# A change to a kernel

A Trainium2 kernel in raw Bass. Each change is traced through the code before it is run; then its result is given, and at the end why.

## The inputs

The reference program's inputs, by name, type and shape:

~~~text
x: float32 [8, 512, 512]
ctx_1024: float32 [8, 512, 512]
mask_BxS2_bk0: bool [8, 512]
L0_attn_w_qkv: float32 [512, 1536]
L0_attn_b_qkv: float32 [1536]
L0_attn_w_dense: float32 [512, 512]
L0_attn_b_dense: float32 [512]
L0_xattn_Wq: float32 [512, 512]
L0_xattn_bq: float32 [512]
L0_xattn_Wk: float32 [512, 512]
L0_xattn_bk: float32 [512]
L0_xattn_Wv: float32 [512, 512]
L0_xattn_bv: float32 [512]
L0_xattn_Wo: float32 [512, 512]
L0_xattn_bo: float32 [512]
L0_ffn_Wg: float32 [512, 8]
L0_ffn_bg: float32 [8]
L0_ffn_W1: float32 [8, 512, 512]
L0_ffn_b1: float32 [8, 512]
L0_ffn_W2: float32 [8, 512, 512]
L0_ffn_b2: float32 [8, 512]
~~~

## The kernel

This version passes the check below. Parts that the changes do not touch are left out, as marked.

~~~python
import concourse.bass as bass
from concourse import mybir
from collections import namedtuple
from contextlib import ExitStack
ALU = mybir.AluOpType
ACT = mybir.ActivationFunctionType
AX_X = mybir.AxisListType.X
F32 = mybir.dt.float32
F32R = mybir.dt.float32r
BF16 = mybir.dt.bfloat16
I32 = mybir.dt.int32
U8 = mybir.dt.uint8
P = 128
B, S, D = 8, 512, 512
H, HD = 16, 32
KT = D // P
NB = S // P
G, J = 4, 4
N_EXPERT = 8
DX = D + 4
# ... lines 21 to 27 stand in the diff
    LAYERS = 2
    NB_ALL = LAYERS * B
    NG = NB_ALL * G
    FIRST_CROSS = B * G
# ... lines 32 to 38 stand in the diff
        return 0 <= b < NB_ALL
    def crosses(b):
        return b >= B
    def is_cross(n):
        return n >= FIRST_CROSS
    def in_groups(n):
        return 0 <= n < NG
    def third(n):
        b, g = divmod(n, G)
        what, of, t = (("v", b, 3), ("wo", b - 1, 1), ("wo", b - 1, 3), ("v", b + 1, 1))[g]
        return (what, of, t) if in_batch(of) and (what, of) != ("wo", NB_ALL - 1) else None
    def fourth(n):
        b, g = divmod(n, G)
        what, of, t = (("wo", b - 1, 0), ("wo", b - 1, 2), ("v", b + 1, 0), ("v", b + 1, 2))[g]
# ... lines 53 to 59 left out
    def finished(n, q):
        if q == 0:
            return unit(n - 1, 3)
        return unit(n, {4: 0, 10: 1, 14: 2}[q]) if q in (4, 10, 14) else None
    def turned_aux(n, q):
        b, g = divmod(n, G)
        if g == 1 and in_batch(b + 1) and crosses(b + 1) and q in (6, 8, 10, 14):
            return ("c", b + 1, min((q - 6) // 2, 3))
        return None
    def turned_s(n, q):
# ... lines 70 to 81 stand in the diff
            return None
        at_step = ({(0, 13): 0, (0, 14): 1, (0, 15): 2, (1, 9): 3} if crosses(b + 1) else
# ... lines 84 to 92 left out
    def normalized(n, q):
        b, g = divmod(n, G)
        if g != 1 or not in_batch(b + 1):
            return None
# ... lines 97 to 126 stand in the diff
              False: ((("x", 3),), (("r", 0), ("r", 2)), (("r", 1), ("r", 3)), (("x", 0),), (("x", 1),), (("x", 2),))}
    load_q = {True: {("r", 0): (3, 4), ("x", 3): (1, 5), ("r", 3): (2, 2), ("c", 0): (3, 3), ("c", 2): (1, 7),
                     ("r", 1): (1, 11), ("c", 1): (3, 5), ("c", 3): (1, 9), ("r", 2): (1, 15),
# ... lines 130 to 136 stand in the diff
    for e in range(RING):
        seq = [(what, b - 1 if what == "r" else b + 1, t) for b in range(-1, NB_ALL + 1) for what, t in shares[crosses(b + 1)][e]]
# ... lines 139 to 145 left out
        for i, key in enumerate(seq):
# ... lines 147 to 151 left out
        for (what, t), (g, q) in load_q[crosses(b + 1)].items():
# ... lines 153 to 168 left out
    with ExitStack() as ctx:
        def sb(nm, shape, dt=F32):
            return ctx.enter_context(nc.sbuf_tensor(f"attn_{nm}", shape, dt))
        def ps(nm, shape):
            return ctx.enter_context(nc.psum_tensor(f"attn_{nm}", shape, F32))
        def sem(nm):
            return ctx.enter_context(nc.semaphore(f"attn_{nm}"))
        W = [sb("w_high", [P, KT, 4, D], F32R), sb("w_low", [P, KT, 4, D], F32R)]
        stack = sb("stack", [P, 2, 2, J, S], F32R)
        xT = [sb("xT_high", [P, KT, S], F32R), sb("xT_low", [P, KT, S], F32R)]
        cT = [sb("cT_high", [P, KT, S], F32R), sb("cT_low", [P, KT, S], F32R)]
        oT = [sb("oT_high", [P, ORING, S], F32R), sb("oT_low", [P, ORING, S], F32R)]
        V = sb("V", [P, VRING, D])
# ... lines 182 to 193 stand in the diff
        ln_const = sb("ln_const", [P, 3, 2])
# ... lines 195 to 202 stand in the diff
        raw_high, raw_done = sem("raw_high"), sem("raw_done")
        const_loaded, const_step = sem("const_loaded"), sem("const_step")
        mask_loaded, mask_ready, mask_stored = sem("mask_loaded"), sem("mask_ready"), sem("mask_stored")
        tri_ready, tri_stored, tri_loaded = sem("tri_ready"), sem("tri_stored"), sem("tri_loaded")
        swap_loaded, swap_high, swap_done = [sem(f"swap_loaded_{i}") for i in range(4)], sem("swap_high"), sem("swap_done")
        swap_copied = sem("swap_copied")
# ... lines 209 to 224 stand in the diff
        in_rows, mid_rows, out_rows, ctx_rows = [a.rearrange("b (t p) d -> b p t d", p=P) for a in (x_in, x_mid, x_out, ctx_in)]
# ... lines 226 to 234 stand in the diff
        N_CONST = 15
        N_STEP = 9
        def wait_unit(eng, u):
            eng.wait_ge(pj_full, unit_at[u] + 1)
        def unit_bank(u):
            return pj[:, bank_at[u][0]]
        def unit_taken(eng, u):
# ... lines 242 to 254 stand in the diff
            e, i = row_at[key]
            eng.wait_ge(rows_loaded[e], 16 * (i + 1))
        def stacked_by(m, j):
            return stacked_by_pool if is_cross(m) and j == POOL_HEAD else stacked[j]
        def wait_head(eng, m, j):
            mine = max(m - FIRST_CROSS, -1)
            masks = 2 * (mine // G) + min(mine % G, 1) + 1 if mine >= 0 else 0
# ... lines 262 to 268 stand in the diff
            return bias[:, int(is_cross(n)), which, n % G:n % G + 1]
        def source(what, b):
            return cT if what != "q" and crosses(b) else xT
        def wait_swap(eng, s, k, done):
            eng.wait_ge(done, swap_no[s, k] + 1)
        block = ctx.enter_context(nc.Block())
        def weight_views(i):
            src, to, of = weights[i]
            raw = raw_buffers[i]
            return src, raw, [to(W[h]) for h in range(2)], of(raw)
        N_SPLIT = 2 * KT + 1
        def split_views(i):
            if i == 2 * KT:
                _, _, to, of = weight_views(KT)
                return KT, to, of
            _, _, to, of = weight_views(i % KT)
            what = slice(0, 2) if i < KT else slice(2, 3)
# ... lines 286 to 299 left out
        def wait_to_stack(eng, m, j):
            unit_taken(eng, ("k", m))
            unit_taken(eng, ("q", m))
            if m >= 2:
                eng.wait_ge(st_full, Q * (m - 2) + J * (NB - 1) + j + 1)
        @block.sync
        def _(sp):
            def load_row(key):
                what, b, t = key
                old = row_before[key]
                if old:
# ... lines 311 to 317 stand in the diff
                if what == "tri":
                    sp.dma_start(row_block(key)[:, 0:S // 2], scratch_tri).then_inc(loaded, 16)
                elif what == "bias":
                    sp.dma_start(row_block(key), b_out.partition_broadcast(P)).then_inc(loaded, 16)
                elif what == "c":
                    sp.dma_start(row_block(key), ctx_rows[b - B][:, t]).then_inc(loaded, 16)
# ... lines 324 to 338 left out
            for i in range(len(weights)):
                src, raw, _, _ = weight_views(i)
                sp.dma_start(raw_dst(raw, src), src).then_inc(raw_loaded[i], 16)
            load_biases(nc, sp, bias, const_loaded)
            sp.wait_ge(tri_stored, 16)
            sp.dma_start(cT[1][:, 0, S // 2:S].bitcast(F32), scratch_tri).then_inc(tri_loaded, 16)
            for n, q in steps:
                m, j = n + 2, q - J * (NB - 1)
# ... lines 347 to 352 stand in the diff
                for key in load_at.get((n, q), ()):
                    if key not in early:
                        load_row(key)
                if q == 7 and 1 <= n <= 4:
                    sp.dma_start(scratch_w[n - 1], cross_weights[n - 1]).then_inc(swap_copied, 16)
# ... lines 358 to 368 left out
        def _(pool):
            pool.memset(tri_f32.bitcast(BF16), 0.0).then_inc(tri_ready, 1)
            pool.wait_ge(tri_ready, 1)
            pool.affine_select(out=tri_f32.bitcast(BF16), in_=tri_f32.bitcast(BF16), compare_op=ALU.is_ge, fill=LOWEST, base=S - P,
                               pattern=[[-1, S]], channel_multiplier=1).then_inc(tri_ready, 1)
# ... lines 374 to 380 stand in the diff
            pool.affine_select(out=ident[:], in_=ident[:], compare_op=ALU.not_equal, fill=1.0, base=0,
                               pattern=[[-1, P]], channel_multiplier=1).then_inc(const_step, 1)
            pool.dma_start(mask_u8.bitcast(I32), mask_in).then_inc(mask_loaded, 16)
            def layernorm_scale(b, half):
# ... lines 385 to 389 left out
                pool.wait_ge(ln_ready, 4 * i + 2)
                pool.tensor_tensor(nmr[:, c], mv[:, c, 0], rstd[:, c], ALU.mult).then_inc(ln_ready, 1)
                pool.wait_ge(ln_ready, 4 * i + 3)
                pool.tensor_tensor(nmr[:, c], nmr[:, c], ln_const[:, 2], ALU.mult).then_inc(ln_ready, 1)
            def mask_diagonal(n, kb, half):
                pool.wait_ge(exp_done, Q * n + J * kb + 2 * half + 2)
# ... lines 396 to 413 stand in the diff
                    pool.wait_ge(biased[t], 16 * b)
                to = (out_rows[b - B] if crosses(b) else mid_rows[b])[:, t]
                pool.dma_start(to, (b_out if crosses(b) else b_mid).partition_broadcast(P), accum_op=ALU.add).then_inc(biased[t], 16)
            for half in range(2):
# ... lines 418 to 424 stand in the diff
            pool.tensor_scalar(mask_f32, mask_u8, LOWEST, None, ALU.mult).then_inc(mask_ready, 1)
            pool.wait_ge(mask_ready, 1)
            pool.dma_start(scratch_mask, mask_f32).then_inc(mask_stored, 16)
            pool.wait_ge(mask_stored, 16)
            pool.sem_inc(const_step, 1)
            for n, q in steps:
                if q % J >= 2 and in_groups(n) and not is_cross(n):
                    mask_diagonal(n, q // J, q % J - 2)
# ... lines 433 to 441 stand in the diff
                if scaled(n, q):
                    layernorm_scale(*scaled(n, q))
        @block.scalar
        def _(act):
# ... lines 446 to 450 left out
            def normalize(b, t):
                to = row_block(("x", b, t))
                act.wait_ge(ln_ready, 4 * (2 * b + t // 2 + 1))
                act.activation(to, to, ACT.Identity, scale=rstd[:, t:t + 1], bias=nmr[:, t:t + 1]).then_inc(xn_ready, 1)
            def high_of_rows(key):
                what, b, t = key
# ... lines 457 to 459 left out
                to = (cT if what == "c" else xT)[0]
                act.copy(to[:, :, t * P:(t + 1) * P], turned_bank(key)).then_inc(high_done, 1)
            def high_of_qk(u):
                which, m = "qk".index(u[0]), u[1]
                if m >= 1 and u[0] == "k":
                    for j in range(J):
                        wait_head(act, m - 1, j)
# ... lines 467 to 511 stand in the diff
                act.copy(W[0][:, k, s], W[1][:, k, s].bitcast(F32)).then_inc(swap_high, 1)
            for t in range(NB):
                normalize(0, t)
            for n, q in steps:
                if (n, q) == (-3, 14):
                    high_of_weights(0)
                if (n, q) == (-2, 1):
                    for i in range(1, N_SPLIT):
                        high_of_weights(i)
                    act.wait_ge(const_loaded, 16 * N_CONST)
                if (n, q) == (-1, 0):
# ... lines 523 to 553 stand in the diff
        def _(dve):
            def low_of_weights(i):
                dve.wait_ge(raw_high, i + 1)
                _, (high, low), raw = split_views(i)
                dve.tensor_tensor(low, raw, high.bitcast(F32), ALU.subtract).then_inc(raw_done, 1)
            def row_stats(b, t):
# ... lines 560 to 563 left out
                dve.bn_stats(stats[:, t], row_block(("x", b, t))).then_inc(ln_stats, 1)
                dve.wait_ge(ln_stats, 2 * i + 1)
                dve.bn_aggr(mv[:, t], stats[:, t]).then_inc(ln_stats, 1)
            def low_of_rows(key):
                what, b, t = key
                dve.wait_ge(high_done, hi_at[key] + 1)
# ... lines 570 to 578 stand in the diff
                dve.scalar_tensor_tensor(out=stage[:, 3 * which], in0=unit_bank(u), scalar=bias_of(m, which),
                                         in1=stage_f32[:, 1 + which], op0=ALU.add,
# ... lines 581 to 623 stand in the diff
                to = row_block(("r", LAST, t))
                wait_row(dve, ("r", LAST, t))
                wait_row(dve, BIAS_AT)
                dve.tensor_tensor(to, to, row_block(BIAS_AT), ALU.add).then_inc(last_biased, 1)
            def add_last_rows(t):
                to = row_block(("r", LAST, t))
# ... lines 630 to 632 left out
            def add_rows(u):
                _, b, t = u
                to = row_block(("r", b, t))
# ... lines 636 to 646 left out
            for n, q in steps:
                if (n, q) == (-3, 15):
                    low_of_weights(0)
                if (n, q) == (-2, 1):
                    for i in range(1, 2 * KT):
                        low_of_weights(i)
# ... lines 653 to 660 stand in the diff
                    for key in found[:1]:
# ... lines 662 to 664 left out
                        low_of_rows(t)
# ... lines 666 to 687 stand in the diff
                    row_stats(*measured(n, q))
                before = divmod(Q * n + q - 1, Q)
                if before in swap_at:
                    low_of_swap(*swap_at[before])
                if n == NG - 1 and q >= NB * (J - 1):
                    add_last_bias(q - NB * (J - 1))
            for t in range(NB):
# ... lines 695 to 723 stand in the diff
                if k == 0:
                    i, nth = bank_at[u]
                    if nth >= 1:
                        pe.wait_ge(pj_free[i], nth)
# ... lines 728 to 736 left out
                for i, (x, y) in enumerate(SPLIT):
# ... lines 738 to 745 left out
                    else:
                        _, b, t = u
                        if i == 0:
                            pe.wait_ge(oT_ready, G * b + k + 1)
                        op = pe.matmul(bank, oT[x][:, (G * b + k) % ORING, t * P:(t + 1) * P], W[y][:, k, 3],
                                       start=start, stop=stop)
                if k == KT - 1:
# ... lines 753 to 784 stand in the diff
                if not is_cross(n):
                    pe.wait_ge(masked, 2 * (NB * n + kb + 1))
                for j in range(J):
                    cols = slice((g * J + j) * HD, (g * J + j + 1) * HD)
# ... lines 789 to 810 stand in the diff
                for i, (x, y) in enumerate(SPLIT):
                    op = pe.matmul(last_bank[t], oT[x][:, (G * LAST + k) % ORING, t * P:(t + 1) * P], W[y][:, k, 3],
                                   start=k == 0 and i == 0, stop=k == KT - 1 and i == len(SPLIT) - 1)
                if k == KT - 1:
# ... lines 815 to 821 stand in the diff
                    scores_T(n, q // J, q % J)
                for key in found[:1]:
# ... lines 824 to 827 left out
                    chunk(u, k)
# ... lines 829 to 835 stand in the diff
                            turn(t)
                for key in found[1:]:
# ... lines 838 to 840 left out
                if q % J == 0:
# ... lines 842 to 849 stand in the diff
                last_chunk(t, KT - 1)
def expert_layer(nc, x_in, x_out, Wg, bg, W1, b1, W2, b2):
    N = B * S
    NT = N // P
    E = N_EXPERT
    TOK = 2 * P
    R = TOK // P
    RING, B2_RING = 4, 2
# ... lines 858 to 890 left out
    with ExitStack() as ctx:
        def sb(nm, shape, dt=F32):
            return ctx.enter_context(nc.sbuf_tensor(f"moe_{nm}", shape, dt))
        def ps(nm, shape):
            return ctx.enter_context(nc.psum_tensor(f"moe_{nm}", shape, F32))
        def sem(nm):
            return ctx.enter_context(nc.semaphore(f"moe_{nm}"))
# ... lines 898 to 902 left out
        rows = sb("rows", [P, RING, R, DX])
# ... lines 904 to 912 left out
        ident = sb("ident", [P, P])
# ... lines 914 to 917 left out
        def carve(flat):
            used = [0]
            def take(n, dt=F32):
                words = n if dt in (F32, I32) else (n + 1) // 2
                part = flat[:, used[0]:used[0] + words]
# ... lines 923 to 928 left out
        turned = [free[s // NB][:, (s % NB) * D:(s % NB + 1) * D] for s in range(2 * NB)]
# ... lines 930 to 950 left out
        ones = take(P)
# ... lines 952 to 962 left out
        top, first, total = take(NT), take(NT), take(NT)
# ... lines 964 to 979 left out
        py = ps("py", [P, R, D])
# ... lines 981 to 989 left out
        const_step, const_loaded = sem("const_step"), sem("const_loaded")
# ... lines 991 to 1213 left out
            def normalize(T):
                act.wait_ge(gathered[T.slot], T.landed + 16 * T.R)
                act.sem_inc(waited, 1)
                for r in range(T.R):
                    act.activation(xn[:, r], rows[:, T.slot, r, 0:D], ACT.Identity, scale=rows[:, T.slot, r, D + 1:D + 2],
                                   bias=rows[:, T.slot, r, D + 2:D + 3]).then_inc(normed, 1)
# ... lines 1220 to 1614 left out
def kernel(**inputs):
# ... lines 1616 to 1621 left out
    for name in _INS:
# ... lines 1623 to 1626 left out
        args.append(nc.dram_tensor(f"in_{name}_dram", a.shape, _mybir.dt.from_np(a.dtype), kind="ExternalInput").ap())
    args.append(nc.dram_tensor("out_0_dram", (B, S, D), _mybir.dt.float32, kind="ExternalOutput").ap())
# ... lines 1629 to 1631 left out
~~~

## The check

Each version is built for the chip and then run in the instruction-level simulator with its race detector on. The run must end, and the outputs must be finite and agree with the reference within bounds. A version can fail by a data race, a semaphore race, a deadlock, NaN or inf, wrong values, a read of memory that it has not written, or a refusal by the build. The simulator fills memory that was never written with NaN and refuses most reads of bytes that still belong to an earlier tile. The race detector takes semaphore waits and drains, with what follows from them, as order. Queue order serves between TensorE's matmuls and transposes, except in the row-tile case below; on another engine it does not order a compute instruction's write after an earlier compute instruction's read, whatever the distance. It also counts as data races, when nothing orders them, two engines on one PSUM bank and 32-partition quadrant, reads included; two matmuls from different row tiles of one tiling mode into one bank and quadrant; and two Pool instructions in which different Q7 cores both read or both write the same 16 partitions, the cores being counted from each operand's start partition. A wait on an engine's compute instruction covers its earlier compute instructions. Most reads of SBUF or PSUM bytes last written under another tensor's name are refused, padding included.

## Change 1, to the kernel above

~~~diff
--- before.py
+++ after.py
@@ -21,7 +21,8 @@
 EPS = 1e-5
 LOWEST = -(2.0 ** 100)
 SCALE = float(HD) ** -0.5
-ROW_MASK, ROW_MAX = 96, 97
+ROW_MASK, ROW_LSE = 96, 97
+LARGEST = 2.0 ** 127
 SPLIT = ((0, 0), (0, 1), (1, 0))
 def attention_layers(nc, x_in, x_mid, x_out, ctx_in, mask_in, scratch_mask, scratch_tri, scratch_w,
                      self_weights, cross_weights, load_biases, b_mid, b_out):
@@ -32,7 +33,8 @@
     Q = J * NB
     VRING, ORING = 5, 5
     POOL_HEAD = 3
-    N_SCORES = (2, 1, 1, 2, 1, 1, 2, 1, 1, 2, 1, 1, 0, 0, 0, 0)
+    N_SCORES = (2, 1, 1, 1, 1, 1, 2, 1, 2, 1, 1, 1, 0, 0, 0, 1)
+    AHEAD = 1
     CHUNKS = ((), (0, 1), (2,), (3,), (), (4,), (5,), (6,), (), (7,), (8,), (9,), (), (10, 11), (12, 13), (14, 15))
     steps = [(n, q) for n in range(-G, NG + G) for q in range(Q)]
     def in_batch(b):
@@ -70,12 +72,12 @@
         b, g = divmod(n, G)
         return ("x", b + 1, q - 12) if g == 1 and in_batch(b + 1) and q >= 12 else None
     def scores_of(n, q):
+        if q == Q - 1:
+            return [(n + 2, 0, i) for i in range(AHEAD)] if in_groups(n + 2) else []
         if not in_groups(n + 1):
             return []
-        first = sum(N_SCORES[:q])
+        first = AHEAD + sum(N_SCORES[:q])
         return [(n + 1, i // NB, i % NB) for i in range(first, first + N_SCORES[q])]
-    def adds_before(n):
-        return 6 * n
     def measured(n, q):
         b, g = divmod(n, G)
         if not in_batch(b + 1):
@@ -97,30 +99,32 @@
         t = ({3: 0, 4: 1, 12: 2, 13: 3} if crosses(b + 1) else {3: 0, 4: 1, 5: 2, 6: 3}).get(q)
         return None if t is None or b < 0 else (b + 1, t)
     banks = [[], []]
-    units, aux, s_seq, his = [], [], [], []
+    units, ring, score_seq, turned_seq, his = [], [], [], [], []
     for n, q in steps:
         for u, k in chunks_of(n, q):
             if k == 0:
                 units.append(u)
                 banks[u in (unit(n, 1), unit(n, 3))].append(u)
-        if turned_aux(n, q):
-            aux.append(turned_aux(n, q))
-        if q == 0 and in_groups(n - 1):
-            aux.append(("den", n - 1))
+        found, turned = scores_of(n, q), [t for t in (turned_aux(n, q), turned_s(n, q)) if t]
+        ring += found[:1]
+        if q == Q - 1:
+            ring += turned
         if q == 13 and in_groups(n + 1):
-            aux.append(("mT", n + 1))
-        s_seq += scores_of(n, q)[:1]
-        if turned_s(n, q):
-            s_seq.append(turned_s(n, q))
-        s_seq += scores_of(n, q)[1:]
+            ring.append(("mT", n + 1))
+        if q < Q - 1:
+            ring += turned
+        ring += found[1:]
+        score_seq += found
+        turned_seq += turned
         u = finished(n, q)
         if u and u[0] in ("k", "q"):
             his.append(u)
         his += [t for t in (turned_aux(n, q), turned_s(n, q)) if t]
     unit_at = {u: i for i, u in enumerate(units)}
     bank_at = {u: (i, k) for i in range(2) for k, u in enumerate(banks[i])}
-    aux_at = {key: i for i, key in enumerate(aux)}
-    s_at = {key: i for i, key in enumerate(s_seq)}
+    ring_at = {key: i for i, key in enumerate(ring)}
+    score_at = {key: i for i, key in enumerate(score_seq)}
+    turned_at = {key: i for i, key in enumerate(turned_seq)}
     hi_at = {key: i for i, key in enumerate(his)}
     shares = {True: ((("r", 0), ("x", 3), ("r", 3)), (("c", 0), ("c", 2), ("r", 1)), (("c", 1), ("c", 3), ("r", 2)),
                      (("x", 0),), (("x", 1),), (("x", 2),)),
@@ -130,7 +134,7 @@
                      ("x", 0): (3, 5), ("x", 1): (3, 5), ("x", 2): (3, 5)},
               False: {("x", 0): (3, 5), ("x", 1): (3, 5), ("x", 2): (3, 5), ("x", 3): (3, 5),
                       ("r", 0): (3, 6), ("r", 1): (0, 8), ("r", 2): (1, 8), ("r", 3): (2, 4)}}
-    RING = len(shares[True])
+    RING, BANKS = len(shares[True]), 3
     LAST, SPARE = NB_ALL - 1, RING - 2
     TRI_AT, BIAS_AT = ("tri", B + 1, 0), ("bias", LAST + 1, 0)
     row_at, row_before = {}, {}
@@ -182,12 +186,13 @@
         probs = sb("probs", [P, 3, J, S])
         rows = sb("rows", [P, RING, D])
         stage = sb("stage", [P, 4, S], F32R)
-        o_sb = sb("o_sb", [P, S])
-        rec = sb("rec", [P, S])
         ident = sb("ident", [P, P])
-        ones = sb("ones", [P, HD])
-        m_neg = sb("m_neg", [Q, P], F32R)
+        zero = sb("zero", [P, 1], BF16)
+        lse_rows = sb("lse_rows", [Q, 2, P], F32R)
         m_col = sb("m_col", [P, 2, Q])
+        sum_col = sb("sum_col", [P, 2, Q])
+        log_col = sb("log_col", [P, Q])
+        lse_col = sb("lse_col", [P, Q])
         bias = sb("bias", [P, LAYERS, 3, G])
         stats = sb("stats", [P, NB, 6])
         mv = sb("mv", [P, NB, 2])
@@ -195,8 +200,7 @@
         rstd = sb("rstd", [P, NB])
         nmr = sb("nmr", [P, NB])
         pj = ps("pj", [P, 2, S])
-        extra = ps("extra", [P, S])
-        sS = ps("sS", [P, 2, S])
+        sS = ps("sS", [P, BANKS, S])
         sT = ps("sT", [P, 2, S])
         o_ps = ps("o_ps", [P, S])
         raw_loaded = [sem(f"raw_loaded_{i}") for i in range(KT + 1)]
@@ -209,16 +213,14 @@
         masked = sem("masked")
         rows_loaded = [sem(f"rows_loaded_{i}") for i in range(RING)]
         stacked, stacked_by_pool = [sem(f"stacked_{j}") for j in range(J)], sem("stacked_by_pool")
-        max_ready, max_stacked = sem("max_ready"), sem("max_stacked")
+        measured_max, summed_row = sem("measured_max"), sem("summed_row")
+        logged, lse_ready, lse_split, lse_stacked = sem("logged"), sem("lse_ready"), sem("lse_split"), sem("lse_stacked")
         stored = [sem(f"stored_{t}") for t in range(NB)]
         ln_stats, ln_ready, xn_ready = sem("ln_stats"), sem("ln_ready"), sem("xn_ready")
         pj_full, pj_free, high_done = sem("pj_full"), [sem("pj_free_0"), sem("pj_free_1")], sem("high_done")
-        aux_full, aux_free = sem("aux_full"), sem("aux_free")
-        s_full, s_free = sem("s_full"), sem("s_free")
+        ring_full, turned_free = sem("ring_full"), sem("turned_free")
         st_full, exp_done, pv_done = sem("st_full"), sem("exp_done"), sem("pv_done")
-        added, inverse_done = sem("added"), sem("inverse_done")
-        refined, o_scaled = sem("refined"), sem("o_scaled")
-        o_copied, o_divided, oT_high, oT_ready = sem("o_copied"), sem("o_divided"), sem("oT_high"), sem("oT_ready")
+        oT_high, oT_ready = sem("oT_high"), sem("oT_ready")
         last_full = sem("last_full")
         summed, biased, last_biased = sem("summed"), [sem(f"biased_{t}") for t in range(NB)], sem("last_biased")
         stage_f32, stack_f32 = stage[:].bitcast(F32), stack[:].bitcast(F32)
@@ -226,9 +228,9 @@
         weights = self_weights()
         raw_flat = probs[:].rearrange("p i j s -> p (i j s)")
         raw_buffers = [raw_flat[:, 3 * D * k:3 * D * (k + 1)] for k in range(KT)] + [V[:, 1:VRING].rearrange("p t d -> p (t d)")]
-        mask_f32 = o_sb[0:B, :]
+        mask_f32 = rows[0:B, 2]
         mask_u8 = V[0:B, 0, 0:S // 4].bitcast(U8)
-        tri_f32 = rec[:, 0:S // 2]
+        tri_f32 = rows[:, 1, 0:S // 2]
         tri_at = [flat.bitcast(BF16) for flat in (cT[1][:, 0, S // 2:S], rows[:, RING - 1, 0:S // 2])]
         LAST_CHUNKS = {(NG - 1, q): (i % NB, i // NB) for i, q in enumerate((1, 2, 3, 4, 5, 6, 7, 8, 9, 11, 13, 15))}
         last_bank = [pj[:, 0], pj[:, 1], sS[:, 0], sS[:, 1]]
@@ -242,13 +244,22 @@
             i, k = bank_at[u]
             eng.wait_ge(pj_free[i], k + 1)
         def wait_turned(eng, key):
-            if key[0] == "c":
-                eng.wait_ge(aux_full, aux_at[key] + 1)
+            eng.wait_ge(ring_full, ring_at[key] + 1)
+        def bank_of(key):
+            return sS[:, ring_at[key] % BANKS]
+        def turned_bank(key):
+            return bank_of(key).rearrange("p (k s) -> p k s", k=KT)
+        def ring_taken(eng, key):
+            if key[0] == "mT":
+                eng.wait_ge(lse_split, 2 * key[1] + 2)
+            elif key[0] in ("x", "c"):
+                eng.wait_ge(turned_free, turned_at[key] + 1)
             else:
-                eng.wait_ge(s_full, s_at[key] + 1)
-        def turned_bank(key):
-            bank = extra[:] if key[0] == "c" else sS[:, s_at[key] % 2]
-            return bank.rearrange("p (k s) -> p k s", k=KT)
+                eng.wait_ge(summed_row, score_at[key] + 1)
+        def column(m, j, qb):
+            return slice(NB * j + qb, NB * j + qb + 1)
+        def width_of(m, qb):
+            return S if is_cross(m) else (qb + 1) * P
         def row_block(key):
             return rows[:, row_at[key][0]]
         def wait_row(eng, key):
@@ -262,7 +273,7 @@
             before = FIRST_CROSS if is_cross(m) and j == POOL_HEAD else 0
             eng.wait_ge(stacked_by(m, j), 16 * N_PIECE * (m + 1 - before) + 16 * masks)
         def tile_of(n, kb):
-            return probs[:, (2 * n + (0, 1, 2, 1)[kb]) % 3]
+            return probs[:, (NB * n + kb) % 3]
         def from_q(n, kb):
             return 0 if is_cross(n) else kb * P
         def bias_of(n, which):
@@ -311,7 +322,7 @@
                     if old[0] == "r":
                         sp.wait_ge(stored[old[2]], 16 * (old[1] + 1))
                     elif old[0] == "tri":
-                        sp.wait_ge(s_free, s_at[FIRST_CROSS - 1, J - 1, NB - 1] + 1)
+                        sp.wait_ge(measured_max, Q * FIRST_CROSS)
                     else:
                         wait_turned(sp, old)
                 loaded = rows_loaded[row_at[key][0]]
@@ -347,6 +358,11 @@
                 if j >= 0 and in_groups(m) and not (is_cross(m) and j == POOL_HEAD) and not (m == 0 and j % 2):
                     wait_to_stack(sp, m, j)
                     stack_head(sp, m, j)
+                if q == 14 and in_groups(n + 1):
+                    for part in range(2):
+                        sp.wait_ge(lse_split, 2 * (n + 1) + part + 1)
+                        sp.dma_start(stack_f32[ROW_LSE + part:ROW_LSE + part + 1, (n + 1) % 2, 0].rearrange("o j s -> o (j s)"),
+                                     lse_rows[:, part].bitcast(F32)).then_inc(lse_stacked, 16)
                 u = finished(n - 1, 14) if q == 2 else finished(n, 0) if q == 3 else None
                 if u and u[0] == "wo":
                     store_row(u[1], u[2])
@@ -374,7 +390,7 @@
             pool.wait_ge(tri_ready, 2)
             pool.dma_start(scratch_tri, tri_f32).then_inc(tri_stored, 16)
             pool.memset(ident[:], 0.0).then_inc(const_step, 1)
-            pool.memset(ones[:], -1.0).then_inc(const_step, 1)
+            pool.memset(zero[:], 0.0).then_inc(const_step, 1)
             for i, value in enumerate((EPS, -0.5, -1.0)):
                 pool.memset(ln_const[:, i], value).then_inc(const_step, 1)
             pool.wait_ge(const_step, 5)
@@ -396,18 +412,10 @@
                 diag = tile_of(n, kb)[:, 2 * half:2 * half + 2, kb * P:(kb + 1) * P]
                 pool.affine_select(out=diag, in_=diag, compare_op=ALU.is_ge, fill=0.0, base=0,
                                    pattern=[[0, 2], [1, P]], channel_multiplier=-1).then_inc(masked, 1)
-            def add_probs(n, kb, j0, j1):
-                q0, js = from_q(n, kb), slice(j0, j1)
-                pool.wait_ge(exp_done, Q * n + J * kb + j1)
-                pool.wait_ge(pv_done, NB * n + 1)
-                if not is_cross(n):
-                    pool.wait_ge(masked, 2 * (NB * n + kb) + (j1 + 1) // 2)
-                if kb == 2:
-                    pool.wait_ge(added, adds_before(n) + j1)
-                total = tile_of(n, 0)[:, js, q0:S]
-                pool.tensor_tensor(total, total, tile_of(n, kb)[:, js, q0:S], ALU.add).then_inc(added, 1)
-            adds_at = {False: {6: ((1, 0, 1),), 8: ((1, 1, 2),), 10: ((1, 2, 3),), 11: ((1, 3, 4),), 12: ((2, 0, 2), (2, 2, 4))},
-                       True: {8: ((1, 0, 1), (1, 1, 2), (1, 2, 3), (1, 3, 4)), 12: ((2, 0, 2), (2, 2, 4))}}
+            def normalize(b, t):
+                to = row_block(("x", b, t))
+                pool.wait_ge(ln_ready, 4 * (2 * b + t // 2 + 1))
+                pool.tensor_scalar(to, to, rstd[:, t:t + 1], nmr[:, t:t + 1], ALU.mult, ALU.add).then_inc(xn_ready, 1)
             def add_bias(b, t):
                 pool.wait_ge(stored[t], 16 * (b + 1))
                 if b >= 1:
@@ -418,7 +426,7 @@
                 layernorm_scale(0, half)
             pool.wait_ge(ln_ready, 8)
             pool.wait_ge(const_step, 6)
-            pool.memset(stack_f32[ROW_MASK:ROW_MAX + 1], 1.0).then_inc(const_step, 1)
+            pool.memset(stack_f32[ROW_MASK:ROW_LSE + 2], 1.0).then_inc(const_step, 1)
             pool.wait_ge(const_step, 7)
             pool.memset(stack_f32[ROW_MASK:ROW_MASK + 1, :, 1], 0.0).then_inc(const_step, 1)
             pool.wait_ge(mask_loaded, 16)
@@ -433,9 +441,8 @@
                 if q == Q - 1 and in_groups(n + 2) and is_cross(n + 2):
                     wait_to_stack(pool, n + 2, POOL_HEAD)
                     stack_head(pool, n + 2, POOL_HEAD)
-                if in_groups(n) and q in adds_at[is_cross(n)]:
-                    for part in adds_at[is_cross(n)][q]:
-                        add_probs(n, *part)
+                if normalized(n, q):
+                    normalize(*normalized(n, q))
                 u = finished(n - 1, 14) if q == 6 else finished(n, 0) if q == 7 else None
                 if u and u[0] == "wo" and u[1] != LAST:
                     add_bias(u[1], u[2])
@@ -467,45 +474,29 @@
                 wait_unit(act, u)
                 act.activation(stage[:, 1 + which], unit_bank(u), ACT.Identity,
                                bias=bias_of(m, which)).then_inc(high_done, 1)
-            def copy_v(u):
-                _, b, t = u
-                i = NB * b + t
-                if i >= VRING:
-                    old_b, old_t = divmod(i - VRING, NB)
-                    act.wait_ge(pv_done, NB * (G * old_b + G - 1) + old_t + 1)
-                wait_unit(act, u)
-                act.copy(V[:, i % VRING], unit_bank(u)).then_inc(pj_free[bank_at[u][0]], 1)
             def exponent(n, kb, j):
-                if kb == 0 and n >= 1 and j % 2 == 0:
-                    act.wait_ge(pv_done, NB * (n - 1) + 3)
-                    act.wait_ge(added, adds_before(n - 1) + J + j // 2 + 1)
-                if kb in (1, 2) and n >= 1 and j == 0:
-                    act.wait_ge(aux_full, aux_at["den", n - 1] + 1)
-                if kb == 3:
-                    act.wait_ge(pv_done, NB * n + 2)
-                    act.wait_ge(added, adds_before(n) + j + 1)
+                if j == 0 and NB * n + kb >= 3:
+                    act.wait_ge(pv_done, NB * n + kb - 2)
                 i = Q * n + J * kb + j
                 q0 = from_q(n, kb)
                 act.wait_ge(st_full, i + 1)
                 act.activation(tile_of(n, kb)[:, j, q0:S], sT[:, i % 2, q0:S], ACT.Exp, scale=SCALE).then_inc(exp_done, 1)
-            def copy_output(n):
+            def sum_row(key):
+                m, j, qb = key
+                act.wait_ge(measured_max, score_at[key] + 1)
+                at = bank_of(key)[:, 0:width_of(m, qb)]
+                act.activation(at, at, ACT.Exp, scale=-1.0, bias=m_col[:, m % 2, column(*key)],
+                               accum_out=sum_col[:, m % 2, column(*key)]).then_inc(summed_row, 1)
+            def log_of_sums(m):
+                act.wait_ge(summed_row, Q * (m + 1))
+                if m >= 1:
+                    act.wait_ge(lse_ready, m)
+                act.activation(log_col[:], sum_col[:, m % 2], ACT.Ln).then_inc(logged, 1)
+            def high_of_output(n):
                 act.wait_ge(pv_done, NB * (n + 1))
-                if n >= 1:
-                    act.wait_ge(oT_ready, n)
-                act.copy(o_sb[:], o_ps[:]).then_inc(o_copied, 1)
-            def log_of_sums(n):
-                act.wait_ge(aux_full, aux_at["den", n] + 1)
-                if n >= 1:
-                    act.wait_ge(o_divided, n)
-                act.activation(rec[:], extra[:], ACT.Ln, scale=-1.0).then_inc(inverse_done, 1)
-            def inverse_of_sums(n):
-                act.wait_ge(inverse_done, 2 * n + 1)
-                act.activation(rec[:], rec[:], ACT.Exp, scale=-1.0).then_inc(inverse_done, 1)
-            def high_of_output(n):
-                act.wait_ge(o_divided, n + 1)
                 if n >= ORING:
                     wait_unit(act, ("wo", (n - ORING) // G, NB - 1))
-                act.activation(oT[0][:, n % ORING], o_sb[:], ACT.Identity,
+                act.activation(oT[0][:, n % ORING], o_ps[:], ACT.Identity,
                                bias=bias_of(n, 2)).then_inc(oT_high, 1)
             def high_of_swap(s, k):
                 act.wait_ge(swap_loaded[s], 16)
@@ -523,31 +514,22 @@
                     act.wait_ge(const_step, N_STEP)
                     act.wait_ge(raw_done, N_SPLIT)
                 if q == 0 and in_groups(n - 1):
-                    copy_output(n - 1)
-                    log_of_sums(n - 1)
+                    high_of_output(n - 1)
                 if in_groups(n):
                     exponent(n, q // J, q % J)
-                if q == 0 and in_groups(n - 1):
-                    inverse_of_sums(n - 1)
                 u = finished(n, q)
                 if u and u[0] in ("k", "q"):
                     high_of_qk(u)
-                if u and u[0] == "v":
-                    copy_v(u)
-                if normalized(n, q):
-                    normalize(*normalized(n, q))
+                for key in scores_of(*((n, q - 1) if q else (n - 1, Q - 1))):
+                    sum_row(key)
+                if q == 12 and in_groups(n + 1):
+                    log_of_sums(n + 1)
                 for t in (turned_aux(n, q), turned_s(n, q)):
                     if t:
                         high_of_rows(t)
                 if n == -2 and q in (13, 15):
                     wait_to_stack(act, 0, q - 12)
                     stack_head(act, 0, q - 12)
-                if q == 14 and in_groups(n + 1):
-                    act.wait_ge(max_ready, n + 2)
-                    act.dma_start(stack_f32[ROW_MAX:ROW_MAX + 1, (n + 1) % 2, 0].rearrange("o j s -> o (j s)"),
-                                  m_neg[:].bitcast(F32)).then_inc(max_stacked, 16)
-                if q == (6 if n == NG - 1 else 14 if n % G == 2 else 12) and in_groups(n - 1):
-                    high_of_output(n - 1)
                 if (n, q) in swap_at:
                     high_of_swap(*swap_at[n, q])
         @block.vector
@@ -570,9 +552,9 @@
                 cols = slice(t * P, (t + 1) * P)
                 to = cT if what == "c" else xT
                 if key == ("c", B, 2):
-                    dve.wait_ge(s_free, s_at[FIRST_CROSS - 2, J - 1, NB - 1] + 1)
+                    dve.wait_ge(measured_max, Q * (FIRST_CROSS - 1))
                 dve.tensor_tensor(to[1][:, :, cols], turned_bank(key), to[0][:, :, cols].bitcast(F32),
-                                  ALU.subtract).then_inc(aux_free if what == "c" else s_free, 1)
+                                  ALU.subtract).then_inc(turned_free, 1)
             def low_of_qk(u):
                 which, m = "qk".index(u[0]), u[1]
                 dve.wait_ge(high_done, hi_at[u] + 1)
@@ -581,43 +563,42 @@
                                          op1=ALU.subtract).then_inc(pj_free[bank_at[u][0]], 1)
             def maximum(key):
                 m, j, qb = key
-                k = s_at[key]
-                dve.wait_ge(s_full, k + 1)
-                to = m_col[:, m % 2, NB * j + qb:NB * j + qb + 1]
+                wait_turned(dve, key)
+                width = width_of(m, qb)
+                at = bank_of(key)[:, 0:width]
                 if is_cross(m):
-                    dve.tensor_reduce(to, sS[:, k % 2], AX_X, ALU.max).then_inc(s_free, 1)
+                    mask = zero[:].broadcast_to([P, S])
                 else:
-                    width = (qb + 1) * P
-                    tri = tri_at[m == FIRST_CROSS - 1]
                     if m == FIRST_CROSS - 1:
                         wait_row(dve, TRI_AT)
-                    dve.tensor_tensor_reduce(sS[:, k % 2, 0:width], sS[:, k % 2, 0:width],
-                                             tri[:, S - P - qb * P:S - P - qb * P + width],
-                                             1.0, LOWEST, ALU.add, ALU.max, to).then_inc(s_free, 1)
-            def negate_max(m):
-                dve.wait_ge(aux_full, aux_at["mT", m] + 1)
+                    mask = tri_at[m == FIRST_CROSS - 1][:, S - P - qb * P:S - P - qb * P + width]
+                dve.tensor_tensor_reduce(at, at, mask, -SCALE, LARGEST, ALU.add, ALU.min,
+                                         m_col[:, m % 2, column(*key)]).then_inc(measured_max, 1)
+            def lse(m):
+                dve.wait_ge(logged, m + 1)
                 if m >= 1:
-                    dve.wait_ge(max_stacked, 16 * m)
-                dve.tensor_scalar(m_neg[:], extra[0:Q, 0:P], -1.0, None, ALU.mult).then_inc(max_ready, 1)
-                dve.wait_ge(max_ready, m + 1)
-                dve.sem_inc(aux_free, 1)
-            def residual_of_inverse(n):
-                dve.wait_ge(inverse_done, 2 * n + 2)
-                dve.tensor_tensor(extra[:], extra[:], rec[:], ALU.mult).then_inc(refined, 1)
-            def divide(n):
-                dve.wait_ge(o_copied, n + 1)
-                dve.wait_ge(inverse_done, 2 * n + 2)
-                dve.tensor_tensor(o_sb[:], o_sb[:], rec[:], ALU.mult).then_inc(o_scaled, 1)
-            def refine(n):
-                dve.wait_ge(refined, n + 1)
-                dve.wait_ge(o_scaled, n + 1)
-                dve.scalar_tensor_tensor(out=o_sb[:], in0=extra[:], scalar=2.0, in1=o_sb[:], op0=ALU.add,
-                                         op1=ALU.mult).then_inc(o_divided, 1)
-                dve.wait_ge(o_divided, n + 1)
-                dve.sem_inc(aux_free, 1)
+                    dve.wait_ge(ring_full, ring_at["mT", m - 1] + 1)
+                dve.tensor_tensor(lse_col[:], m_col[:, m % 2], log_col[:], ALU.subtract).then_inc(lse_ready, 1)
+            def split_lse(m):
+                wait_turned(dve, ("mT", m))
+                if m >= 1:
+                    dve.wait_ge(lse_stacked, 2 * 16 * m)
+                at = bank_of(("mT", m))[0:Q, 0:P]
+                dve.tensor_scalar(lse_rows[:, 0], at, 1.0 / SCALE, None, ALU.mult).then_inc(lse_split, 1)
+                dve.wait_ge(lse_split, 2 * m + 1)
+                dve.scalar_tensor_tensor(out=lse_rows[:, 1], in0=at, scalar=1.0 / SCALE, in1=lse_rows[:, 0].bitcast(F32),
+                                         op0=ALU.mult, op1=ALU.subtract).then_inc(lse_split, 1)
+            def copy_v(u):
+                _, b, t = u
+                i = NB * b + t
+                if i >= VRING:
+                    old_b, old_t = divmod(i - VRING, NB)
+                    dve.wait_ge(pv_done, NB * (G * old_b + G - 1) + old_t + 1)
+                wait_unit(dve, u)
+                dve.tensor_copy(V[:, i % VRING], unit_bank(u)).then_inc(pj_free[bank_at[u][0]], 1)
             def low_of_output(n):
                 dve.wait_ge(oT_high, n + 1)
-                dve.scalar_tensor_tensor(out=oT[1][:, n % ORING], in0=o_sb[:], scalar=bias_of(n, 2),
+                dve.scalar_tensor_tensor(out=oT[1][:, n % ORING], in0=o_ps[:], scalar=bias_of(n, 2),
                                          in1=oT[0][:, n % ORING].bitcast(F32), op0=ALU.add,
                                          op1=ALU.subtract).then_inc(oT_ready, 1)
             def add_last_bias(t):
@@ -653,8 +634,11 @@
                     dve.wait_ge(const_loaded, 16 * N_CONST)
                 if (n, q) == (-2, 12):
                     low_of_weights(2 * KT)
+                if (n, q) == (-2, Q - 1):
+                    dve.wait_ge(tri_loaded, 16)
                 if (n, q) == (-1, 0):
-                    dve.wait_ge(tri_loaded, 16)
+                    dve.wait_ge(const_step, N_STEP)
+                    dve.wait_ge(raw_done, N_SPLIT)
                 found = scores_of(n, q)
                 before = (n, q - 1) if q else (n - 1, Q - 1)
                 if n == FIRST_CROSS - 3:
@@ -666,22 +650,20 @@
                 if n != FIRST_CROSS - 3:
                     for key in found[:1]:
                         maximum(key)
-                if q == 2 and in_groups(n - 1):
-                    divide(n - 1)
-                if q == 3 and in_groups(n - 1):
-                    residual_of_inverse(n - 1)
-                if q == 4 and in_groups(n - 1):
-                    refine(n - 1)
+                if q == 1 and in_groups(n - 1):
+                    low_of_output(n - 1)
+                if q == 13 and in_groups(n + 1):
+                    lse(n + 1)
+                u = finished(n, q - 1) if q else None
+                if u and u[0] in ("k", "q"):
+                    low_of_qk(u)
+                if q == 14 and in_groups(n + 1):
+                    split_lse(n + 1)
                 u = finished(n, q)
                 if u and u[0] == "wo":
                     add_rows(u)
-                u = finished(n, q - 1) if q else None
-                if u and u[0] in ("k", "q"):
-                    low_of_qk(u)
-                if q == 13 and in_groups(n + 1):
-                    negate_max(n + 1)
-                if q == (7 if n == NG - 1 else 15 if n % G == 2 else 13) and in_groups(n - 1):
-                    low_of_output(n - 1)
+                if u and u[0] == "v":
+                    copy_v(u)
                 for key in found[1:]:
                     maximum(key)
                 if measured(n, q):
@@ -695,29 +677,22 @@
                 add_last_rows(t)
         @block.tensor
         def _(pe):
-            def begin_aux(key):
-                if aux_at[key] >= 1:
-                    pe.wait_ge(aux_free, aux_at[key])
-            def begin_scores(key):
-                if s_at[key] >= 2:
-                    pe.wait_ge(s_free, s_at[key] - 1)
+            def begin(key):
+                if ring_at[key] >= BANKS:
+                    ring_taken(pe, ring[ring_at[key] - BANKS])
             def turn(key):
                 what, b, t = key
+                begin(key)
                 if what == "c":
-                    begin_aux(key)
                     wait_row(pe, key)
                 else:
-                    begin_scores(key)
                     pe.wait_ge(xn_ready, NB * b + t + 1)
                 src, to = row_block(key), turned_bank(key)
                 for k in range(KT):
                     op = pe.transpose(to[:, k], src[:, k * P:(k + 1) * P], ident[:])
-                op.then_inc(aux_full if what == "c" else s_full, 1)
+                op.then_inc(ring_full, 1)
             def wait_rows_split(what, b):
-                if what == "c":
-                    pe.wait_ge(aux_free, aux_at["c", b, NB - 1] + 1)
-                else:
-                    pe.wait_ge(s_free, s_at["x", b, NB - 1] + 1)
+                pe.wait_ge(turned_free, turned_at[what, b, NB - 1] + 1)
             def chunk(u, k):
                 what = u[0]
                 bank = unit_bank(u)
@@ -753,32 +728,31 @@
                     op.then_inc(pj_full, 1)
             def scores(key):
                 m, j, qb = key
-                k = s_at[key]
                 if qb == 0:
                     wait_head(pe, m, j)
-                begin_scores(key)
+                begin(key)
                 width = S if is_cross(m) else max((qb + 1) * P, 2 * P)
-                pe.matmul(sS[:, k % 2, 0:width], stack[0:ROW_MAX, m % 2, 0, j, qb * P:(qb + 1) * P],
-                          stack[0:ROW_MAX, m % 2, 1, j, 0:width], start=True, stop=True).then_inc(s_full, 1)
-            def max_rows(m):
+                pe.matmul(bank_of(key)[:, 0:width], stack[0:ROW_LSE, m % 2, 0, j, qb * P:(qb + 1) * P],
+                          stack[0:ROW_LSE, m % 2, 1, j, 0:width], start=True, stop=True).then_inc(ring_full, 1)
+            def lse_row(m):
                 key = ("mT", m)
-                begin_aux(key)
-                pe.wait_ge(s_free, s_at[m, J - 1, NB - 1] + 1)
-                pe.transpose(extra[0:Q, 0:P], m_col[:, m % 2], ident[:]).then_inc(aux_full, 1)
+                begin(key)
+                pe.wait_ge(lse_ready, m + 1)
+                pe.transpose(bank_of(key)[0:Q, 0:P], lse_col[:], ident[:]).then_inc(ring_full, 1)
             def scores_T(n, kb, j):
                 i = Q * n + J * kb + j
                 if kb == 0 and j == 0:
-                    pe.wait_ge(max_stacked, 16 * (n + 1))
+                    pe.wait_ge(lse_stacked, 2 * 16 * (n + 1))
                 if i >= 2:
                     pe.wait_ge(exp_done, i - 1)
                 q0 = 0 if is_cross(n) else min(kb * P, S - 2 * P)
-                pe.matmul(sT[:, i % 2, q0:S], stack[0:ROW_MAX + 1, n % 2, 1, j, kb * P:(kb + 1) * P],
-                          stack[0:ROW_MAX + 1, n % 2, 0, j, q0:S], start=True, stop=True).then_inc(st_full, 1)
+                pe.matmul(sT[:, i % 2, q0:S], stack[0:ROW_LSE + 2, n % 2, 1, j, kb * P:(kb + 1) * P],
+                          stack[0:ROW_LSE + 2, n % 2, 0, j, q0:S], start=True, stop=True).then_inc(st_full, 1)
             def weighted_values(n, kb):
                 b, g = divmod(n, G)
                 q0 = from_q(n, kb)
                 if kb == 0 and n >= 1:
-                    pe.wait_ge(o_copied, n)
+                    pe.wait_ge(oT_ready, n)
                 if g == 0:
                     unit_taken(pe, ("v", b, kb))
                 pe.wait_ge(exp_done, Q * n + J * (kb + 1))
@@ -789,22 +763,13 @@
                     op = pe.matmul(o_ps[HD * j:HD * (j + 1), q0:S], V[:, (NB * b + kb) % VRING, cols],
                                    tile_of(n, kb)[:, j, q0:S], start=kb == 0, stop=kb == NB - 1)
                 op.then_inc(pv_done, 1)
-            def sums(n):
-                begin_aux(("den", n))
-                pe.wait_ge(added, adds_before(n + 1))
-                q0 = from_q(n, NB - 1)
-                for j in range(J):
-                    pe.matmul(extra[HD * j:HD * (j + 1), :], ones[:], tile_of(n, 0)[:, j], start=True, stop=False)
-                for j in range(J):
-                    op = pe.matmul(extra[HD * j:HD * (j + 1), q0:S], ones[:], tile_of(n, NB - 1)[:, j, q0:S],
-                                   start=False, stop=True)
-                op.then_inc(aux_full, 1)
             def last_chunk(t, k):
                 if k == 0:
                     if t < 2:
                         pe.wait_ge(pj_free[t], len(banks[t]))
                     else:
-                        pe.wait_ge(s_free, len(s_seq))
+                        for key in ring[-BANKS:]:
+                            ring_taken(pe, key)
                     wait_swap(pe, 3, KT - 1, swap_done)
                 if t == 0:
                     pe.wait_ge(oT_ready, G * LAST + k + 1)
@@ -815,7 +780,7 @@
                     op.then_inc(last_full, 1)
             pe.wait_ge(const_step, 6)
             for n, q in steps:
-                if (n, q) == (-1, 0):
+                if (n, q) == (-2, Q - 1):
                     pe.wait_ge(const_step, 8)
                 found, parts = scores_of(n, q), chunks_of(n, q)
                 if in_groups(n) and q:
@@ -829,7 +794,7 @@
                 if (n, q) in LAST_CHUNKS:
                     last_chunk(*LAST_CHUNKS[n, q])
                 if q == 13 and in_groups(n + 1):
-                    max_rows(n + 1)
+                    lse_row(n + 1)
                 if q < Q - 1:
                     for t in (turned_aux(n, q), turned_s(n, q)):
                         if t:
@@ -842,8 +807,6 @@
                     of, kb = (n, q // J - 1) if q else (n - 1, NB - 1)
                     if in_groups(of):
                         weighted_values(of, kb)
-                        if q == 0:
-                            sums(of)
                 if in_groups(n) and q == 0:
                     scores_T(n, 0, 0)
             for t in range(NB):
~~~

### Trace

1. Hunks in order.
- Constants: ROW_LSE=97 and LARGEST appear.
- N_SCORES is rewritten, AHEAD=1 is added, and `scores_of` issues one score of n+2 at q=15. `adds_before` goes.
- The aux and s sequences become one `ring` over BANKS=3, with `score_at` and `turned_at`.
- Buffers: o_sb, rec, ones, m_neg and the `extra` bank go. zero, lse_rows, sum_col, log_col and lse_col come, and sS gets 3 banks.
- Semaphores: ring_full, turned_free, measured_max, summed_row, logged, lse_ready, lse_split and lse_stacked.
- mask_f32 and tri_f32 move into rows slots 2 and 1. `ring_taken`, `bank_of`, `tile_of` are new or changed.
- SP stores two LSE rows in stack rows 97 and 98.
- Pool loses add_probs and takes normalize.
- Act gets sum_row, log_of_sums and high_of_output from o_ps.
- DVE gets maximum with min, lse, split_lse, copy_v and low_of_output.
- PE gets `begin`, lse_row, 99-row scores_T, and loses sums.

2. PSUM count: pj 2, sS 3, sT 2, o_ps 1, which is 8 banks. It fits.

3. Arithmetic of the new softmax. `tensor_tensor_reduce(at, at, mask, -SCALE, LARGEST, ALU.add, ALU.min, ...)` leaves -SCALE*(s+mask) in the bank and -SCALE*max in m_col. `sum_row` then forms exp(-at + m_col) = exp(SCALE*(s-max)), with its sum. `lse_col = m_col - log_col` is -(SCALE*max + ln sum). Multiplied by 1/SCALE, split into two rows and added through rows 97 and 98, it makes exp(SCALE*x) a normalized probability. The k side of those rows is 1.0 from `memset(stack_f32[ROW_MASK:ROW_LSE + 2], 1.0)`. The values agree, and o_ps needs no division.

4. Does tile reuse hold? Tile index 4n+kb mod 3; `exponent` waits pv_done >= 4n+kb-2. For n=0, kb=3 that is 1, the count after tile 0 was used. For n=1, kb=0 it is 2, after tile 1. Masking by Pool is covered, since weighted_values waited `masked`.

5. Early memory. tri_f32 in rows slot 1 is drained by `sp.wait_ge(tri_stored, 16)`. The first user of slots 1 and 2 is an "r" row of batch 0. By then SP has waited lse_split at (-1,14), which DVE raises after `dve.wait_ge(const_step, N_STEP)`, itself after mask_stored. The V slot 0 bytes of mask_u8 are covered by that same wait before the first copy_v at (-1,0). These are ordered.

6. LSE rows. DVE overwrites lse_rows after lse_stacked 32m; both DMAs of one m are counted together and the next pair is issued only after that wait. The old readers of stack rows 97 and 98, scores_T(m-2), are ordered through st_full in wait_to_stack of head 3, by way of the scores that feed lse(m). xn_ready has two incrementers: Act does batch 0 before the loop, while Pool's first is at n=1 behind exp_done, which depends on batch 0 being turned. No mixed count is found.

7. The ring as a schedule. Who frees a score's bank? `ring_taken` waits `summed_row >= score_at + 1`, raised by Act in the step after issue: `for key in scores_of(*((n, q - 1) if q else (n - 1, Q - 1))): sum_row(key)`. N_SCORES without its last entry sums to 15, plus AHEAD is 16, so the counts close.
Plain boundary, n=0 to n=1: ring entries are mT(1) at (0,13), A=(2,0,0) at (0,15), B=(2,0,1) and C=(2,0,2) at (1,0). C has mT three before it, freed by split_lse at q=14. D at (1,1) waits for A, which Act sums in step (1,0). It moves on.

8. Does a turned row ever stand between A and C? `turned_s` is `("x", b + 1, q - 12) if g == 1 and in_batch(b + 1) and q >= 12`. At n=1 (b=0, g=1) the builder of `ring` gives: q=12 x(1,0); q=13 mT(2), x(1,1); q=14 x(1,2); q=15 `ring += found[:1]` A=(3,0,0), then x(1,3). At (2,0), `first = AHEAD + 0`, N_SCORES[0]=2: B=(3,0,1), C=(3,0,2), with no turned entry, since turned_aux also needs g=1. With a as the index of A, x(1,3) is a+1, B is a+2, C is a+3. So `begin(C)` waits for A: summed_row >= score_at[A]+1.

9. Where does Act sum A? Only at its step (2,0). In that step the printed order is: `if q == 0 and in_groups(n - 1): high_of_output(n - 1)`, then `exponent(2, 0, 0)`, then sum_row(A). high_of_output(1) begins with `act.wait_ge(pv_done, NB * (n + 1))`, so pv_done >= 8. PE has raised pv_done to 7 by (1,12): four for n=0, three for n=1. The eighth is weighted_values(1,3), issued on PE at (2,0) under `if q % J == 0`.

10. PE order at (2,0): found[:1], which is B and waits for x(1,1) three before (mT is four before); chunks; then `for key in found[1:]`, which is C; only afterwards `if q % J == 0:` weighted_values(1,3) and then scores_T(2,0,0). Lines 838 to 840 are left out, but the loop header stands before line 841, so C precedes the weighted values whatever they hold. Its wait sits on PE ahead of pv_done's eighth increment.
The cycle: PE waits at C for summed_row(A); Act waits at high_of_output(1) for pv_done 8; pv_done 8 is behind C on PE. Even past that, exponent(2,0,0) needs st_full 33 from scores_T(2,0,0), also behind C. Each engine's stream is taken in order by its sequencer, so neither wait can be overtaken. The TensorE window of the Trainium skill pulls only LDWEIGHTS ahead, not matmuls.

11. Could another increment meet summed_row? It is raised only in sum_row, in score order, so the count for A comes from A alone. Could the cycle be escaped by the position of the q=15 turn in PE? No: the wait uses `ring_at`, built as in step 8. Other double steps, such as q=6 with a "c" turn: F, c0, G; G waits for the q=5 score, summed by Act in step 6 after exponent(n,6), whose scores_T is at the start of PE step 6. That one is free. The trouble is special to q=0, where PE issues Act's inputs last.

12. Forecast: numerics, banks and early memory show no fault. The slot cycle at (2,0), between C on PE and high_of_output(1) on Act, arises on every schedule and is met in the first batch. No race was found before it. The run is expected to stop in deadlock.

Verdict before the run: it deadlocks (chance of passing: 5 in 100).

### Result

The version deadlocked.

~~~text
DeadlockException: Deadlock detected!
simulate(): machine quiescent with 32 timeline(s) still parked — deadlock:
  core 0 I-13629: parked on SemWait { wait: SyncWait { sync_type: semaphore, id: 135, ant_name: Some("attn_summed_row"), wait_mode: sem_ge_imm, wait_value: Some(49), wait_reg: None }, receive_overhead_ns: 29 }
  core 0 I-180: parked on SemWait { wait: SyncWait { sync_type: semaphore, id: 148, ant_name: Some("attn_pj_free_0"), wait_mode: sem_ge_imm, wait_value: Some(7), wait_reg: None }, receive_overhead_ns: 0 }
  core 0 I-2339: parked on SemWait { wait: SyncWait { sync_type: semaphore, id: 154, ant_name: Some("attn_exp_done"), wait_mode: sem_ge_imm, wait_value: Some(34), wait_reg: None }, receive_overhead_ns: 35 }
[cut]
~~~

## Trying a fix

Steps 8 to 10 found it. In the message, cut after three entries, `attn_summed_row` at 49 is `score_at` 48 plus one: A=(3,0,0), awaited by C at (2,0). A repair must keep C out of q=0; moving one `N_SCORES` entry to q=1 keeps `AHEAD` and the 16.

~~~diff
--- before.py
+++ after.py
@@ -34,5 +34,5 @@
     VRING, ORING = 5, 5
     POOL_HEAD = 3
-    N_SCORES = (2, 1, 1, 1, 1, 1, 2, 1, 2, 1, 1, 1, 0, 0, 0, 1)
+    N_SCORES = (1, 2, 1, 1, 1, 1, 2, 1, 2, 1, 1, 1, 0, 0, 0, 1)
     AHEAD = 1
     CHUNKS = ((), (0, 1), (2,), (3,), (), (4,), (5,), (6,), (), (7,), (8,), (9,), (), (10, 11), (12, 13), (14, 15))
~~~

At (2,0) only B is issued, and its bank waits for x(1,2), freed without the new group's inputs. Act can then sum A before PE needs it at q=1, where the second score waits for A and the third for x(1,3). Later double steps, with and without "c" turns, find their slot three back freed earlier. The counts still total 16. Left-out Pool schedules in cross batches, and races the deadlock hid, remain the risk. Chance of passing: 77 in 100.

The patched version deadlocked.

~~~text
DeadlockException: Deadlock detected!
simulate(): machine quiescent with 23 timeline(s) still parked — deadlock:
  core 0 I-14290: parked on DeviceAcquire { device: Engine { engine: PE, component: WAIT_STAGE }, role: OTHER, parts: DeviceParts { mask: 65535, mode: 0 } }
  core 0 I-14290: parked on SemWait { wait: SyncWait { sync_type: semaphore, id: 135, ant_name: Some("attn_summed_row"), wait_mode: sem_ge_imm, wait_value: Some(113), wait_reg: None }, receive_overhead_ns: 29 }
  core 0 I-14293: parked on DeviceAcquire { device: Engine { engine: PE, component: WAIT_STAGE }, role: OTHER, parts: DeviceParts { mask: 65535, mode: 0 } }
  core 0 I-2429: parked on SemWait { wait: SyncWait { sync_type: semaphore, id: 154, ant_name: Some("attn_exp_done"), wait_mode: sem_ge_imm, wait_value: Some(98), wait_reg: None }, receive_overhead_ns: 35 }
[cut]
~~~

### A second try, on top of the first

The first fault is gone; one it hid shows. The message, cut after four entries, has `attn_summed_row` at 113: score 112, (7,0,0), which PE awaits at (6,1). Act sums it at (6,0), after `high_of_output(5)`. That call takes the `oT` slot of output 0 and, with `ORING` 5, waits for `("wo", 0, 3)`. By `third` that unit belongs to group 6 and ends at q=13, behind PE's wait. The change set this off by moving `high_of_output` to q=0: the old code took q=14 where `n % G == 2`, from `o_sb`. A repair needs a home for that output until then. A sixth slot costs 4096 bytes per partition, likely too many; one 2048-byte copy suffices, only for `n % G == 1`, freeing `o_ps` early. Other outputs meet finished "wo" units.

~~~diff
--- before.py
+++ after.py
@@ -189,4 +189,5 @@
         ident = sb("ident", [P, P])
         zero = sb("zero", [P, 1], BF16)
+        o_sb = sb("o_sb", [P, S])
         lse_rows = sb("lse_rows", [Q, 2, P], F32R)
         m_col = sb("m_col", [P, 2, Q])
@@ -221,5 +222,5 @@
         ring_full, turned_free = sem("ring_full"), sem("turned_free")
         st_full, exp_done, pv_done = sem("st_full"), sem("exp_done"), sem("pv_done")
-        oT_high, oT_ready = sem("oT_high"), sem("oT_ready")
+        oT_high, oT_ready, o_copied = sem("oT_high"), sem("oT_ready"), sem("o_copied")
         last_full = sem("last_full")
         summed, biased, last_biased = sem("summed"), [sem(f"biased_{t}") for t in range(NB)], sem("last_biased")
@@ -273,4 +274,6 @@
             before = FIRST_CROSS if is_cross(m) and j == POOL_HEAD else 0
             eng.wait_ge(stacked_by(m, j), 16 * N_PIECE * (m + 1 - before) + 16 * masks)
+        def output_of(n):
+            return o_sb[:] if n % G == 1 else o_ps[:]
         def tile_of(n, kb):
             return probs[:, (NB * n + kb) % 3]
@@ -493,9 +496,17 @@
                     act.wait_ge(lse_ready, m)
                 act.activation(log_col[:], sum_col[:, m % 2], ACT.Ln).then_inc(logged, 1)
+            def copy_output(n):
+                act.wait_ge(pv_done, NB * (n + 1))
+                if n >= G:
+                    act.wait_ge(oT_ready, n - G + 1)
+                act.copy(o_sb[:], o_ps[:]).then_inc(o_copied, 1)
             def high_of_output(n):
-                act.wait_ge(pv_done, NB * (n + 1))
+                if n % G == 1:
+                    act.wait_ge(o_copied, n // G + 1)
+                else:
+                    act.wait_ge(pv_done, NB * (n + 1))
                 if n >= ORING:
                     wait_unit(act, ("wo", (n - ORING) // G, NB - 1))
-                act.activation(oT[0][:, n % ORING], o_ps[:], ACT.Identity,
+                act.activation(oT[0][:, n % ORING], output_of(n), ACT.Identity,
                                bias=bias_of(n, 2)).then_inc(oT_high, 1)
             def high_of_swap(s, k):
@@ -515,5 +526,8 @@
                     act.wait_ge(raw_done, N_SPLIT)
                 if q == 0 and in_groups(n - 1):
-                    high_of_output(n - 1)
+                    if n % G == 2:
+                        copy_output(n - 1)
+                    else:
+                        high_of_output(n - 1)
                 if in_groups(n):
                     exponent(n, q // J, q % J)
@@ -531,4 +545,6 @@
                     wait_to_stack(act, 0, q - 12)
                     stack_head(act, 0, q - 12)
+                if q == 14 and n % G == 2 and in_groups(n - 1):
+                    high_of_output(n - 1)
                 if (n, q) in swap_at:
                     high_of_swap(*swap_at[n, q])
@@ -599,5 +615,5 @@
             def low_of_output(n):
                 dve.wait_ge(oT_high, n + 1)
-                dve.scalar_tensor_tensor(out=oT[1][:, n % ORING], in0=o_ps[:], scalar=bias_of(n, 2),
+                dve.scalar_tensor_tensor(out=oT[1][:, n % ORING], in0=output_of(n), scalar=bias_of(n, 2),
                                          in1=oT[0][:, n % ORING].bitcast(F32), op0=ALU.add,
                                          op1=ALU.subtract).then_inc(oT_ready, 1)
@@ -651,5 +667,5 @@
                     for key in found[:1]:
                         maximum(key)
-                if q == 1 and in_groups(n - 1):
+                if q == (15 if n % G == 2 else 1) and in_groups(n - 1):
                     low_of_output(n - 1)
                 if q == 13 and in_groups(n + 1):
@@ -753,5 +769,8 @@
                 q0 = from_q(n, kb)
                 if kb == 0 and n >= 1:
-                    pe.wait_ge(oT_ready, n)
+                    if n % G == 2:
+                        pe.wait_ge(o_copied, b + 1)
+                    else:
+                        pe.wait_ge(oT_ready, n)
                 if g == 0:
                     unit_taken(pe, ("v", b, kb))
~~~

At (6,0) Act now waits only for `pv_done`, copies, and reaches the sum; `oT` is written at q=14, after the "wo" unit. Counts keep their order: each `oT_high` and `oT_ready` still rises once per group, and `o_copied` once per batch. The copy is reused after `oT_ready` n-3. Space grows by 2048 bytes where the change gave back about 3400. The risk is the cross batches, whose Pool and row-load schedule is partly left out. Chance of passing: 68 in 100.

The patched version passed the check.

The pass confirms both cures together; the patched version was not run on a chip. The first try's run had cleared the ring's cycle alone. Given up are 2048 bytes per partition and, for one output per batch, the direct path from `o_ps`. "A repair must keep C out of q=0" is false: `sum_row(A)` before `high_of_output` would also break that cycle. In the first try, the scores at q=1 are the group's third, C, which waits for A, and its fourth, which waits for x(1,3). In the second try, `copy_output(5)` at (6,0) waits for `oT_ready` 2 as well as for `pv_done`. That `third` names the unit which ends at q=13 rests on `unit`, whose lines are left out.

## Why change 1 failed

The deciding rule is in the code: a semaphore wait holds everything behind it on its engine, so a bank or slot must be released without help from work queued behind the request for it. The skill pages say that matmuls keep program order and ScalarE is strict FIFO, so a chip would hang too.

In the earlier passing kernel, scores and turned x rows alternated over two banks that DVE freed through `s_free`. No score's bank was released by an Act instruction.

The second fault falls under the same rule, with a ring of outputs in place of banks. At q=0 of group 4b+6, the third group after batch b's own, the moved write would make six outputs live: the four of batch b, still needed by `("wo", b, 3)`, and two of the next. `ORING` holds five. Before the change `copy_output` emptied `o_ps` at q=0 without touching `oT`, and the later `high_of_output` met a finished unit. Neither cycle depends on timing.

The trace in hindsight. The forecast of a deadlock was right, by the real cause. Steps 8 to 10 decided it: ring order, Act's order, then PE's order.

Step 10 is false in "B and waits for x(1,1) three before (mT is four before)". The ring runs x(1,0), mT(2), x(1,1), x(1,2), A, x(1,3), B, C. Three before B is x(1,2), and mT(2) is five before B. The finding survives, since that turned row's release does not need pv_done 8.

Step 11's "The trouble is special to q=0" holds for the bank ring, but the trace did not follow the moved `high_of_output` into its wait for the "wo" unit. The list in step 12 therefore missed a second deadlock at group 6, which the first one hid.

The failing run stopped at its hang and settled nothing about races beyond it or about the output values. The patched version's pass bears out steps 3 to 6 as far as the check reaches. Lines 838 to 840 were unseen, as step 10 said, but could not move C behind the weighted values.

To carry over. When a bank ring's release moves to another engine, list the ring entries at each group boundary, including interleaved ones. Check that the releasing instruction does not sit behind a wait whose increment the allocating engine issues after it asks for the bank. When a write into a ring moves earlier, count again how many entries are live at once.
